# A change to a kernel

A Trainium2 kernel in Tile for eight cores. Each change is traced through the code before it is run; then its result is given, and at the end why.

## The inputs

From the reference program:

~~~python
kernel_name = 'mk_vit_tower_cls_d1_tok_img512_r4_51b2c3'
~~~

The reference program's inputs, by name, type and shape, before any split over the cores:

~~~text
x: bfloat16 [64, 3, 96, 96]
cls_tok: bfloat16 [1, 1, 128]
L0_tok_w: bfloat16 [128, 768]
L0_tok_b: bfloat16 [128]
L0_attn_Wq: bfloat16 [128, 128]
L0_attn_Wk: bfloat16 [128, 128]
L0_attn_Wv: bfloat16 [128, 128]
L0_attn_Wb: bfloat16 [8, 128]
L0_attn_mixing: bfloat16 [8, 128]
L0_attn_Wd: bfloat16 [128, 128]
L0_attn_bd: bfloat16 [128]
L0_ffn_g1: bfloat16 [128, 8]
L0_ffn_g2: bfloat16 [8, 128, 8]
L0_ffn_W1: bfloat16 [8, 8, 128, 256]
L0_ffn_b1: bfloat16 [8, 8, 256]
L0_ffn_W2: bfloat16 [8, 8, 256, 128]
L0_ffn_b2: bfloat16 [8, 8, 128]
~~~

## The kernel

This version passes the check below.

~~~python
import numpy as np
import concourse.bass as bass
import concourse.tile as tile
import ml_dtypes
from concourse import mybir
from concourse.dve_ops import TENSOR_MUL_SAT
from concourse.kernels.custom_comms.mesh import tile_mesh_allgather_device
BF = mybir.dt.bfloat16
F32 = mybir.dt.float32
F16 = mybir.dt.float16
I32 = mybir.dt.int32
ENG = mybir.EngineType
ALU = mybir.AluOpType
ACTF = mybir.ActivationFunctionType
X = mybir.AxisListType.X
L = 37
NB = 8
T = NB * L
TP = 100
NT = 3
NTOK = TP * NT
BIG = 3.0e38
LAG = 2
AHEAD = 3
SB = 16.0
def input_shard_spec():
    return {"x": (("core_a", "core_b", "hbm"), None, None, None)}
def kernel(tc: tile.TileContext, ins: dict, outs: list) -> None:
    nc = tc.nc
    out = outs[0]
    x = ins["x"]
    consts = np.zeros((128, 128), np.float32)
    consts[:, :128] = np.eye(128)
    ind = np.zeros((2, NTOK), np.float32)
    for t in range(T):
        ind[1 if t % L == 0 else 0, t] = 1.0
    consts_d = nc.inline_tensor(consts.astype(ml_dtypes.bfloat16), name="consts_tab")
    uc = np.ones((128, 3 * TP), np.float32)
    uc[:TP, :TP] = np.triu(np.ones((TP, TP)), 1) - 1000.0 * np.eye(TP)
    io = np.zeros((128, 304), np.float32)
    io[:, 0:300] = np.arange(300)[None, :] - 1000.0
    for t in range(NT):
        io[:, 300 + t] = np.arange(128) + 128 * t - 1000.0
    uc_d = nc.inline_tensor(uc.astype(ml_dtypes.bfloat16), name="uc_tab")
    io_d = nc.inline_tensor(io.astype(np.float16), name="io_tab")
    ind_d = nc.inline_tensor(ind.astype(ml_dtypes.bfloat16), name="ind_tab")
    from contextlib import ExitStack
    with ExitStack() as es:
        wp = es.enter_context(tc.sbuf_pool(name="wp", bufs=1))
        front = ExitStack()
        dp = es.enter_context(tc.tile_pool(name="dp", bufs=1, space=bass.MemoryType.DRAM))
        ph = es.enter_context(tc.psum_pool(name="ph", bufs=1))
        vp = es.enter_context(tc.sbuf_pool(name="vp", bufs=1))
        sp = front.enter_context(tc.sbuf_pool(name="sp", bufs=1))
        pp = es.enter_context(tc.psum_pool(name="pp", bufs=1))
        def bank(shape, dtype, name):
            return pp.tile(shape, dtype, name=name, tag="w", bufs=6)
        xs = sp.tile([96, 3, 768], BF, name="xs")
        xv = x.rearrange("b c (k r) w -> c b k (r w)", r=8)
        tokw = sp.tile([128, 768], BF, name="tokw")
        wqk = sp.tile([128, 2, 128], BF, name="wqk")
        wvd_in = sp.tile([128, 2, 128], BF, name="wvd_in")
        nc.scalar.dma_start(out=tokw[:], in_=ins["L0_tok_w"][:, :])
        for c in range(3):
            eng = (nc.sync, nc.scalar, nc.sync)[c]
            for b0 in range(0, 8, 8):
                eng.dma_start(out=xs[:, c, :], in_=xv[c])
        idb = wp.tile([128, 128], BF, name="idb")
        nc.gpsimd.dma_start(out=idb[:], in_=consts_d[:, :])
        bw = sp.tile([64, 2, 256], BF, name="bw")
        nc.gpsimd.dma_start(out=bw[:, 0, :], in_=ins["L0_ffn_b1"].rearrange("g e h -> (g e) h"))
        nc.gpsimd.dma_start(out=bw[:, 1, :], in_=ins["L0_ffn_W1"].rearrange("g e d h -> (g e) d h")[:, 127, :])
        mw = sp.tile([16, 128], BF, name="mw")
        nc.gpsimd.dma_start(out=mw[0:8], in_=ins["L0_attn_mixing"][:, :])
        nc.gpsimd.dma_start(out=mw[8:16], in_=ins["L0_attn_Wb"][:, :])
        indt = sp.tile([2, NTOK], BF, name="indt")
        nc.gpsimd.dma_start(out=indt[:], in_=ind_d[:, :])
        bc2 = sp.tile([2, 128], BF, name="bc2")
        nc.gpsimd.dma_start(out=bc2[0:1], in_=ins["L0_tok_b"][None, :])
        nc.gpsimd.dma_start(out=bc2[1:2], in_=ins["cls_tok"][0])
        nc.sync.dma_start(out=wqk[:, 0, :], in_=ins["L0_attn_Wq"][:, :])
        nc.sync.dma_start(out=wqk[:, 1, :], in_=ins["L0_attn_Wk"][:, :])
        nc.scalar.dma_start(out=wvd_in[:, 0, :], in_=ins["L0_attn_Wv"][:, :])
        nc.scalar.dma_start(out=wvd_in[:, 1, :], in_=ins["L0_attn_Wd"][:, :])
        bd = sp.tile([1, 128], BF, name="bd")
        nc.sync.dma_start(out=bd[:], in_=ins["L0_attn_bd"][None, :])
        gt = sp.tile([128, 72], F32, name="gt")
        gtb = sp.tile([128, 72], BF, name="gtb")
        nc.sync.dma_start(out=gtb[:, 0:8], in_=ins["L0_ffn_g1"][:, :])
        nc.sync.dma_start(out=gtb[:, 8:72].rearrange("d (g e) -> d g e", g=8), in_=ins["L0_ffn_g2"].rearrange("g d e -> d g e"))
        b2n = wp.tile([64, 128], BF, name="b2n")
        nc.sync.dma_start(out=b2n[:], in_=ins["L0_ffn_b2"].rearrange("g e h -> (g e) h"))
        uct = wp.tile([128, 3 * TP], BF, name="uct")
        nc.sync.dma_start(out=uct[:], in_=uc_d[:, :])
        iot = wp.tile([128, 304], F16, name="iot")
        nc.sync.dma_start(out=iot[:], in_=io_d[:, :])
        w1s, w2s = [], []
        for g in range(8):
            w1s.append(wp.tile([128, 8, 256], BF, name=f"w1_{g}"))
            w2s.append(wp.tile([128, 8, 2, 128], BF, name=f"w2_{g}"))
        nc.scalar.preload_act_table_set("natural_log_exp_and_others")
        ones = sp.tile([1, 128], BF, name="ones")
        nc.vector.memset(ones[:], 1.0)
        epst = sp.tile([128, 1], F32, name="epst")
        nc.vector.memset(epst[:], 1e-5)
        pT = sp.tile([128, 6, 3 * 128], BF, name="pT")
        nc.vector.memset(pT[:, :, 0:T].rearrange("p k (b l) -> p k b l", l=L)[:, :, :, 0], 0.0)
        nc.vector.memset(pT[:, :, T:], 0.0)
        onesE = sp.tile([128, 2, 2, 16], BF, name="onesE")
        nc.vector.memset(onesE[:], 0.0)
        nc.vector.memset(onesE[:, 0, 0, :], 1.0)
        nc.vector.memset(onesE[:, 1, 1, :], 1.0)
        xnT = sp.tile([128, 7 * L + 64 + 1], BF, name="xnT")
        nc.vector.memset(xnT[:, NTOK:], 0.0)
        AT = sp.tile([128, NB * 8 * L + 32], BF, name="AT")
        nc.vector.memset(AT[:, NB * 8 * L:], 0.0)
        ctxT = sp.tile([128, NTOK], BF, name="ctxT")
        nc.vector.memset(ctxT[:, T:], 0.0)
        vm = sp.tile([128, 2, 4, 4, 2, 16], BF, name="vm")
        nc.vector.memset(vm[:], 0.0)
        mine = wp.tile([128, NT, 128], BF, name="mine")
        every = wp.tile([128, 8, NT * 128], BF, name="every")
        nc.vector.memset(mine[:], 0.0)
        for g in range(2):
            nc.gpsimd.memset(w1s[g][:, 0, 0:1], 0.0)
        vrow = sp.tile([64, 256], BF, name="vrow")
        vra = sp.tile([64, 256], F32, name="vra")
        nc.gpsimd.tensor_scalar(vra[:], bw[:, 0, :], 1.0 / SB, None, op0=ALU.mult)
        nc.gpsimd.tensor_tensor(vrow[:], vra[:], bw[:, 1, :], op=ALU.subtract)
        vd = dp.tile([64, 256], BF, name="vd")
        nc.gpsimd.dma_start(out=vd[:], in_=vrow[:])
        for g in range(2, 8):
            nc.gpsimd.tensor_copy(w1s[g][0:64, 0, 0:1], vrow[:, 0:1])
        for g in range(8):
            nc.gpsimd.tensor_copy(w2s[g][0:64, 0, 0, 0:1], vrow[:, 0:1])
        def ztile(shape, dtype, name, val=0.0):
            t = wp.tile(shape, dtype, name=name)
            flat = t[:].rearrange("p " + " ".join("abc"[:len(shape) - 1]) + " -> p (" + " ".join("abc"[:len(shape) - 1]) + ")") if len(shape) > 2 else t[:]
            nc.gpsimd.memset(flat.bitcast(F32) if dtype == BF else flat, val)
            return t
        selg = ztile([128, NT, 8], BF, "selg")
        cg = ztile([128, NT, 192], BF, "cg")
        xb = ztile([128, NT, 128], BF, "xb")
        posP = ztile([128, NT, 8], F32, "posP", 5000.0)
        vbs = {}
        def load1(g):
            nc.sync.dma_start(out=w1s[g][:], in_=ins["L0_ffn_W1"][g].rearrange("e d h -> d e h"))
        def loadv(g):
            vbs[g] = vp.tile([128, 8, 256], BF, name="vb", tag="vb", bufs=3)
            nc.sync.dma_start(out=vbs[g][:], in_=vd[g * 8:(g + 1) * 8, :].partition_broadcast(128))
            nc.gpsimd.tensor_tensor(w1s[g][:], w1s[g][:], vbs[g][:], op=ALU.add)
        def load2(g):
            nc.sync.dma_start(out=w2s[g][:], in_=ins["L0_ffn_W2"][g].rearrange("e (p j) d -> p e j d", j=2))
        load1(0)
        load1(1)
        loadv(0)
        loadv(1)
        XgT = ztile([128, 8, NTOK], BF, "XgT")
        cTs = ztile([128, 8, NTOK], BF, "cTs")
        load1(2)
        load2(0)
        loadv(2)
        Ysb = ztile([128, 8, 384], BF, "Ysb")
        for g in range(3, 8):
            load1(g)
            loadv(g)
            load2(g - 2)
        load2(6)
        load2(7)
        DTb = ztile([128, 3, NT, 328], BF, "DTb")
        idf = sp.tile([128, 128], F32, name="idf")
        nid = sp.tile([100, 100], BF, name="nid")
        nc.vector.tensor_copy(idf[:], idb[:])
        nc.vector.tensor_scalar(nid[:], idb[0:100, 0:100], -1.0, None, op0=ALU.mult)
        pw = bank([128, 6, 128], BF, "pw")
        for k in range(6):
            nc.tensor.transpose(pw[:, k, :], tokw[:, k * 128:(k + 1) * 128], idb[:])
        wT = sp.tile([128, 6, 128], BF, name="wT")
        nc.scalar.copy(wT[:], pw[:])
        xr = sp.tile([96, 3, 6, 8, 16], BF, name="xr")
        for c in range(3):
            nc.vector.tensor_copy(xr[:, c], xs[:, c].rearrange("p (i w j) -> p w i j", i=8, w=6))
            pt = bank([128, 6, 96], BF, f"pt{c}")
            for w in range(6):
                nc.tensor.transpose(pt[:, w, :], xr[:, c, w].rearrange("p i j -> p (i j)"), idb[0:96, 0:96])
            ptv = pt.rearrange("p w (b k s) -> p s b k w", b=8, s=2)
            for s in range(2):
                for bh in range(2):
                    bs = slice(bh * 4, bh * 4 + 4)
                    dst = pT[:, c * 2 + s, bh * 4 * L:(bh * 4 + 4) * L].rearrange("p (b l) -> p b l", l=L)[:, :, 1:37].rearrange("p b (k w) -> p b k w", w=6)
                    if s == 0:
                        nc.vector.tensor_copy(dst, ptv[:, s, bs])
                    else:
                        nc.scalar.copy(dst, ptv[:, s, bs])
        h_ps = ph.tile([128, NT, 128], F32, name="h_ps", tag="h", bufs=1)
        first = True
        for k in range(6):
            for j in range(NT):
                nc.tensor.matmul(h_ps[:, j, :], lhsT=pT[:, k, j:384:NT], rhs=wT[:, k, :], start=first, stop=False, skip_group_check=True)
                first = False
        for j in range(NT):
            nc.tensor.matmul(h_ps[0:TP, j, :], lhsT=indt[:, j::NT], rhs=bc2[:], start=False, stop=True, skip_group_check=True)
        pm = bank([128, 16], BF, "pm")
        nc.tensor.transpose(pm[:], mw[:], idb[0:16, 0:16])
        mwT = sp.tile([128, 16], F32, name="mwT")
        nc.vector.tensor_scalar(mwT[:], pm[:], 0.25, None, op0=ALU.mult)
        wkm = sp.tile([128, 8, 128], BF, name="wkm")
        for h in range(8):
            nc.vector.tensor_scalar(wkm[:, h, :], wqk[:, 1, :], mwT[:, h:h + 1], None, op0=ALU.mult)
        M = sp.tile([128, 8, 128], BF, name="M")
        pMs = []
        for i in range(2):
            pM = bank([128, 4, 128], F32, f"pM{i}")
            nc.tensor.matmul(pM[:], lhsT=wqk[:, 0, :], rhs=wkm[:, i * 4:(i + 1) * 4, :], start=True, stop=True)
            pMs.append(pM)
        wvd = sp.tile([128, 2, 128], BF, name="wvd")
        pv = bank([128, 2, 128], BF, "pv")
        nc.tensor.transpose(pv[:, 0, :], wvd_in[:, 0, :], idb[:])
        nc.tensor.transpose(pv[:, 1, :], wvd_in[:, 1, :], idb[:])
        po = tc.keep_in_program_order
        def norm_stats(src, name, pin):
            st = wp.tile([TP, NT, 6], F32, name=name + "st")
            mv = wp.tile([TP, NT, 2], F32, name=name + "mv")
            lv = wp.tile([TP, NT], F32, name=name + "lv")
            rs = wp.tile([TP, NT], F32, name=name + "rs")
            for j in range(NT):
                pin(nc.vector.bn_stats(st[:, j, :], src[0:TP, j, :]))
                pin(nc.vector.bn_aggr(mv[:, j, :], st[:, j, :]))
            pin(nc.scalar.activation(lv[:], mv[:, :, 1], ACTF.Ln, bias=epst[0:TP, :]))
            pin(nc.scalar.activation(rs[:], lv[:], ACTF.Exp, scale=-0.5))
            return mv, rs
        xn = sp.tile([TP, NT, 128], BF, name="xn")
        mv1, rs1 = norm_stats(h_ps, "l1", lambda i: i)
        for i in range(2):
            tc.keep_in_program_order(nc.scalar.copy(M[:, i * 4:(i + 1) * 4, :], pMs[i][:]))
        tc.keep_in_program_order(nc.scalar.copy(wvd[:], pv[:]))
        for j in range(NT):
            nc.vector.tensor_scalar(xn[:, j, :], h_ps[0:TP, j, :], mv1[:, j, 0:1], rs1[:, j:j + 1], op0=ALU.subtract, op1=ALU.mult)
        pxt = bank([128, NT, TP], BF, "pxt")
        for j in range(NT):
            nc.tensor.transpose(pxt[:, j, :], xn[:, j, :], idb[0:TP, 0:TP])
        nc.vector.tensor_copy(xnT[:, 0:NTOK].rearrange("p (t j) -> p j t", j=NT), pxt[:])
        ATv = AT[:, 0:NB * 8 * L].rearrange("p (b h l) -> p b h l", b=NB, h=8)
        for h in range(8):
            pA = bank([128, T], F32, f"pA{h}")
            nc.tensor.matmul(pA[:], lhsT=M[:, h, :], rhs=xnT[:, 0:T], start=True, stop=True)
            pAv = pA.rearrange("p (b l) -> p b l", b=NB)
            if h % 2 == 0:
                nc.vector.tensor_scalar(ATv[:, :, h, :], pAv, mwT[:, 8 + h:9 + h], None, op0=ALU.add)
            else:
                nc.scalar.activation(ATv[:, :, h, :], pAv, ACTF.Identity, bias=mwT[:, 8 + h:9 + h])
        for j in range(NT):
            nc.tensor.matmul(h_ps[0:TP, j, :], lhsT=ones[:, 0:TP], rhs=bd[:], start=False, stop=False, skip_group_check=True)
        cen = sp.tile([128, 128], F32, name="cen")
        nc.vector.tensor_scalar(cen[:], idf[:], -1.0 / 128, None, op0=ALU.add)
        nc.vector.tensor_copy(gt[:], gtb[:])
        pgc = bank([128, 72], F32, "pgc")
        nc.tensor.matmul(pgc[:], lhsT=cen[:], rhs=gt[:], start=True, stop=True)
        gc = sp.tile([128, 72], F32, name="gc")
        nc.scalar.copy(gc[:], pgc[:])
        pvv = bank([128, 4, 128], F32, "pvv")
        for b in range(8):
            o = 64 * (b % 2)
            nc.tensor.matmul(pvv[o:o + 64, b // 2, :], lhsT=xnT[:, b * L:b * L + 64], rhs=wvd[:, 0, :], start=True, stop=True, tile_position=(0, o))
        mxs, PTs = [], []
        pSs, pSTs = [], []
        for i in range(4):
            pS = bank([128, 6, L], F32, f"pS{i}")
            for q in range(6):
                b, ch = 2 * i + q // 3, q % 3
                o = b * 8 * L + ch * 100
                nc.tensor.matmul(pS[:, q, :], lhsT=AT[:, o:o + 128], rhs=xnT[:, b * L:(b + 1) * L], start=True, stop=True)
            mx = sp.tile([100, 6], BF, name=f"mx{i}")
            nc.vector.tensor_reduce(mx[:], pS[0:100], axis=X, op=ALU.max)
            mxs.append(mx)
        pvw = pvv.rearrange("p i (h two c) -> p i h two c", two=2, c=16)
        nc.scalar.copy(vm[:, 0, :, :, 0, :], pvw[:, :, :, 0, :])
        nc.scalar.copy(vm[:, 1, :, :, 1, :], pvw[:, :, :, 1, :])
        pCD = [pp.tile([128, 2, 4, L], F32, name="pCD0", tag="y", bufs=1), bank([128, 2, 4, L], F32, "pCD1")]
        for i in range(4):
            pST = bank([128, 8 * L], F32, f"pST{i}")
            for u in range(2):
                b, o = 2 * i + u, 64 * u
                nc.tensor.matmul(pST[o:o + 64, :], lhsT=xnT[:, b * L:b * L + 64], rhs=AT[:, b * 8 * L:(b + 1) * 8 * L], start=True, stop=False, tile_position=(0, o), skip_group_check=True)
            for u in range(2):
                o = 64 * u
                for ch in range(3):
                    n = 100 if ch < 2 else 96
                    nc.tensor.matmul(pST[o:o + 64, ch * 100:ch * 100 + n], lhsT=mxs[i][:, u * 3 + ch:u * 3 + ch + 1].to_broadcast([100, 64]), rhs=nid[:, 0:n], start=False, stop=ch == 2, tile_position=(0, o), skip_group_check=True)
            if i % 2 == 0:
                PTs.append(sp.tile([128, 2, 8, L], BF, name=f"PT{i}"))
            nc.scalar.activation(PTs[i // 2][:, i % 2], pST.rearrange("p (h l) -> p h l", h=8), ACTF.Exp)
        def head_sums(which, i, n):
            for hq in range(4):
                for par in range(2):
                    for u in range(2):
                        o = 64 * u
                        lt = (vm[o:o + L, par, i, hq] if which == 0 else onesE[o:o + L, par]).rearrange("p a c -> p (a c)")
                        nc.tensor.matmul(pCD[u][32 * hq:32 * hq + 32, which, i:i + n, :], lhsT=lt, rhs=PTs[i // 2][o:o + L, i % 2:i % 2 + n, 2 * hq + par, :],
                                         start=par == 0, stop=par == 1, tile_position=(o, 32 * hq), skip_group_check=True)
        for i in range(0, 4, 2):
            head_sums(0, i, 1)
            head_sums(1, i, 2)
            head_sums(0, i + 1, 1)
        ctv = ctxT[:, 0:T].rearrange("p (i u l) -> p u i l", u=2, l=L)
        for u in range(2):
            rD = sp.tile([128, 4, L], F32, name=f"rD{u}")
            lD = sp.tile([128, 4, L], F32, name=f"lD{u}")
            nc.scalar.activation(lD[:], pCD[u][:, 1], ACTF.Ln)
            nc.scalar.activation(rD[:], lD[:], ACTF.Exp, scale=-1.0)
            nc.vector.tensor_tensor(ctv[:, u], pCD[u][:, 0], rD[:], op=ALU.mult)
        for j in range(NT):
            nc.tensor.matmul(h_ps[0:TP, j, :], lhsT=ctxT[:, j:NTOK:NT], rhs=wvd[:, 1, :], start=False, stop=True, skip_group_check=True)
        hS = [wp.tile([TP, 128], F32, name=f"hS{j}") for j in range(NT)]
        xfT = [wp.tile([128, TP], F32, name=f"xfT{j}") for j in range(NT)]
        pxf = [bank([128, TP], F32, f"pxf{j}") for j in range(NT)]
        for j in range(NT):
            po(nc.scalar.copy(hS[j][:], h_ps[0:TP, j, :]))
        for j in range(NT):
            po(nc.tensor.transpose(pxf[j][:], hS[j][:], idf[0:TP, 0:TP]))
        pl = bank([TP, NT, 72], F32, "pl")
        for j in range(NT):
            po((nc.scalar.copy if j == 1 else nc.vector.tensor_copy)(xfT[j][:], pxf[j][:]))
            po(nc.tensor.matmul(pl[:, j, :], lhsT=xfT[j][:], rhs=gc[:], start=True, stop=True))
        st2, mv2 = wp.tile([TP, NT, 6], F32, name="st2"), wp.tile([TP, NT, 2], F32, name="mv2")
        lv2, rs2 = wp.tile([TP, NT], F32, name="lv2"), wp.tile([TP, NT], F32, name="rs2")
        mx8 = wp.tile([TP, NT, 8], F32, name="mx8")
        def stats(j):
            po(nc.vector.bn_stats(st2[:, j, :], hS[j][:]))
            po(nc.vector.bn_aggr(mv2[:, j, :], st2[:, j, :]))
        stats(0)
        stats(1)
        for j in range(NT):
            po(nc.vector.max(mx8[:, j, :], pl[:, j, 0:8]))
        po(nc.vector.tensor_tensor(selg[0:TP], pl[:, :, 0:8], mx8[:, :, 1:2].to_broadcast([TP, NT, 8]), op=ALU.is_ge))
        stats(2)
        po(nc.scalar.activation(lv2[:], mv2[:, :, 1], ACTF.Ln, bias=epst[0:TP, :]))
        po(nc.scalar.activation(rs2[:], lv2[:], ACTF.Exp, scale=-0.5))
        plv = pl.rearrange("p j (r e) -> p j r e", e=8)
        def rt(name, R, last=8):
            return wp.tile([TP, NT, R, last] if last else [TP, NT, R], F32, name=name)
        cntI = wp.tile([1, 4, 8], I32, name="cntI")
        cntF = wp.tile([1, 3, 8], F32, name="cntF")
        ppos = bank([TP, 4, 8], F32, "ppos")
        def slots():
            po(nc.tensor.matmul(ppos[:, 0:3, :], lhsT=uct[0:TP, 0:TP], rhs=selg[0:TP], start=True, stop=False, skip_group_check=True))
            for i in range(NT):
                po(nc.tensor.matmul(ppos[:, i + 1:4, :], lhsT=uct[0:TP, TP:2 * TP], rhs=selg[0:TP, i:i + 1, :].to_broadcast([TP, 3 - i, 8]), start=False, stop=i == 2, skip_group_check=True))
        def slots_out():
            po(nc.vector.tensor_copy(posP[0:TP], ppos[:, 0:3, :]))
            po(nc.vector.tensor_scalar(cntI[:, 1], ppos[0:1, 3, :], 48.0, None, op0=ALU.max))
        slots2 = [lambda t=t: po(nc.vector.tensor_scalar(cntF[:, t], cntI[:, 1], 128.0 * (t + 1), None, op0=ALU.is_gt)) for t in range(2)] + [
            lambda: po(nc.vector.tensor_scalar(cntI[:, 2:4], cntF[:, 0:2], 124.0, 4.0, op0=ALU.mult, op1=ALU.add)),
            lambda: po(nc.vector.tensor_tensor(cntF[:, 2], cntF[:, 0], cntF[:, 1], op=ALU.add)),
            lambda: po(nc.vector.tensor_scalar(cntI[:, 0], cntF[:, 2], 128.0, 128.0, op0=ALU.mult, op1=ALU.add))]
        why = "computed as max(count, 48) with a count of at most 300, as 4 or 128, or as 128, 256 or 384"
        regs = {}
        used = {}
        def pin_new(start):
            ins = nc.cur_bb.bb.instructions
            new = [i for i in ins[start:]]
            last = {}
            for i in ins[:start]:
                last[i.engine] = i
            for i in new:
                p = last.get(i.engine)
                if p is not None:
                    tc.add_manual_dep(i, p.name, mybir.DependencyInfo(mybir.DependencyClass.NoSync, mybir.DependencyReason.DATA), reason="program order")
                last[i.engine] = i
        def load_regs(engs, row, keys, lo, hi, why):
            n = len(keys)
            start = len(nc.cur_bb.bb.instructions)
            for eng, e in engs:
                _, vals = nc.values_load_multi_w_load_instructions(cntI[0:1, row:row + n, :].rearrange("p r g -> p (r g)"), engines=[eng], min_val=lo, max_val=hi, skip_runtime_bounds_check_because=why)
                base = used.get(eng, 0)
                used[eng] = base + 8 * n
                for q in range(2 * n):
                    rs = [e.shape_register(base + q * 4 + i) for i in range(4)]
                    e.move_shape(rs, [[(1, vals[q * 4 + i])] for i in range(4)])
                    for i in range(4):
                        regs[eng, keys[q // 2], (q % 2) * 4 + i] = rs[i]
            pin_new(start)
        def rP(ap, g):
            return ap.shape_from_register(regs[ENG.PE, "n", g])
        def rA(ap, g, key="n"):
            return ap.shape_from_register(regs[ENG.Activation, key, g])
        def rV(ap, g, key="n"):
            return ap.shape_from_register(regs[ENG.DVE, key, g])
        pb = wp.tile([128, 8, NTOK], F16, name="pb")
        D = wp.tile([128, 8, NT, NTOK], BF, name="D")
        def onehot(g):
            for j in range(NT):
                po(nc.vector.tensor_scalar(rV(D[:, g, j, :], g), rV(iot[:, 0:NTOK], g), posP[:, j, g:g + 1], None, op0=ALU.is_equal))
        def dispatch(g, alloc):
            px = alloc([128, NTOK], F32, "px")
            for j in range(NT):
                po(nc.tensor.matmul(rP(px[:], g), lhsT=xb[:, j, :], rhs=rP(D[:, g, j, :], g), start=j == 0, stop=j == NT - 1))
            po(nc.scalar.activation(rA(XgT[:, g, :], g), rA(px[:], g), ACTF.Copy))
        def slot_gates(g, alloc):
            pg = alloc([128, NTOK], F32, "pg")
            for j in range(NT):
                po(nc.tensor.matmul(rP(pg[:], g), lhsT=cg[:, j, 8 * g:8 * g + 128], rhs=rP(D[:, g, j, :], g), start=j == 0, stop=j == NT - 1))
            po(nc.scalar.activation(rA(cTs[0:8, g, :], g), rA(pg[0:8, :], g), ACTF.Copy))
        def posbc_mm(g, alloc):
            pq = alloc([128, NTOK], F32, "pq")
            for j in range(NT):
                po(nc.tensor.matmul(pq[:, j * TP:NTOK], lhsT=selg[:, j, g:g + 1].to_broadcast([128, 128]), rhs=uct[:, 0:NTOK - j * TP], start=j == 0, stop=j == NT - 1, skip_group_check=True))
            return lambda: po(nc.scalar.copy(pb[:, g, :], pq[:]))
        def posbc(g, alloc):
            posbc_mm(g, alloc)()
        tt, V, A = nc.vector.tensor_tensor, nc.vector, nc.scalar
        def bc8(ap, R):
            return ap.unsqueeze(3).to_broadcast([TP, NT, R, 8])
        class Level2:
            def __init__(self, r0, r1, nm):
                self.r0, self.R = r0, r1 - r0
                R = self.R
                self.lg = plv[:, :, r0:r1, :]
                self.m1, self.m2, self.den, self.rden, self.c1 = (rt(q + nm, R, 0) for q in ("m1", "m2", "den", "rden", "c1"))
                self.lz, self.ez, self.t2, self.sel, self.cu = (rt(q + nm, R) for q in ("lz", "ez", "t2", "sel", "cu"))
            def peak(self):
                po(V.tensor_reduce(self.m1[:], self.lg, axis=X, op=ALU.max))
            def diff(self):
                po(tt(self.lz[:], self.lg, bc8(self.m1[:], self.R), op=ALU.subtract))
            def exps(self):
                for j in range(NT):
                    po(A.activation(self.ez[:, j], self.lz[:, j], ACTF.Exp, scale=rs2[:, j:j + 1]))
            def tail(self):
                R, r = self.R, self.r0 - 1
                return [
                    lambda: po(V.scalar_tensor_tensor(self.t2[:], self.lz[:], 0.0, self.ez[:], op0=ALU.is_lt, op1=ALU.mult)),
                    lambda: po(V.tensor_reduce(self.m2[:], self.t2[:], axis=X, op=ALU.max)),
                    lambda: po(tt(self.sel[:], self.ez[:], bc8(self.m2[:], R), op=ALU.is_ge)),
                    lambda: po(V.tensor_scalar(self.den[:], self.m2[:], 1.0, None, op0=ALU.add)),
                    lambda: po(tt(self.cu[:], self.sel[:], self.ez[:], op=ALU.mult)),
                    lambda: po(V.reciprocal(self.rden[:], self.den[:])),
                    lambda: po(tt(self.c1[:], w1g[:, :, r:r + R], self.rden[:], op=ALU.mult)),
                    lambda: po(tt(cg[0:TP, :, 8 * r:8 * (r + R)].rearrange("p j (g e) -> p j g e", e=8), self.cu[:], bc8(self.c1[:], R), op=ALU.mult)),
                ]
        w1g = wp.tile([TP, NT, 8], F32, name="w1g")
        lza, ezA, cuA = (wp.tile([TP, NT, 8], F32, name=q) for q in ("lza", "ezA", "cuA"))
        denA, rdenA, nmr = (wp.tile([TP, NT], F32, name=q) for q in ("denA", "rdenA", "nmr"))
        g3 = [TP, NT, 8]
        slots()
        B0, B1 = Level2(1, 3, "b"), Level2(3, 9, "c")
        B0.peak()
        po(tt(lza[:], pl[:, :, 0:8], mx8[:, :, 0:1].to_broadcast(g3), op=ALU.subtract))
        B0.diff()
        B0.exps()
        slots_out()
        po(tt(lza[:], lza[:], rs2.unsqueeze(2).to_broadcast(g3), op=ALU.mult))
        po(V.scalar_tensor_tensor(nmr[:], mv2[:, :, 0], -1.0, rs2[:], op0=ALU.mult, op1=ALU.mult))
        po(A.activation(ezA[:], lza[:], ACTF.Exp))
        for j in range(NT):
            po(A.activation(xb[0:TP, j, :], h_ps[0:TP, j, :], ACTF.Identity, scale=rs2[:, j:j + 1], bias=nmr[:, j:j + 1]))
        plS = rt("plS", 6)
        po(A.copy(plS[:], plv[:, :, 3:9, :]))
        B1.lg = plS[:]
        for j in range(NT):
            po(V.tensor_scalar(D[:, 0, j, :], iot[:, 0:NTOK], posP[:, j, 0:1], None, op0=ALU.is_equal))
        c0, c1 = posbc_mm(0, bank), posbc_mm(1, bank)
        load_regs(((ENG.PE, nc.tensor),), 1, ["n"], 4, 384, why)
        load_regs(((ENG.Activation, nc.scalar),), 1, ["n"], 4, 384, why)
        tA = [
            lambda: po(tt(cuA[:], selg[0:TP], ezA[:], op=ALU.mult)),
            lambda: po(V.tensor_reduce(denA[:], cuA[:], axis=X, op=ALU.add)),
            lambda: po(V.reciprocal(rdenA[:], denA[:])),
            lambda: po(tt(w1g[:], cuA[:], rdenA.unsqueeze(2).to_broadcast(g3), op=ALU.mult)),
        ]
        tB = B0.tail()
        def fix():
            po(V.tensor_scalar(xb[0:TP, :, 127], xb[0:TP, :, 127], SB, None, op0=ALU.add))
        for f in (slots2[0], tA[0], tB[0], slots2[1], tA[1], tB[1], tA[2], slots2[2], tB[2], tA[3], tB[3], slots2[3], tB[4], fix, tB[5], slots2[4], tB[6], tB[7]):
            f()
        dispatch(0, bank)
        c0()
        c1()
        posbc(2, bank)
        load_regs(((ENG.PE, nc.tensor),), 2, ["t1", "t2"], 4, 384, why)
        c3, c4, c5 = [posbc_mm(i, bank) for i in (3, 4, 5)]
        load_regs(((ENG.DVE, nc.vector),), 0, ["y", "n"], 4, 384, why)
        slot_gates(0, bank)
        c3()
        c4()
        c5()
        front.close()
        hp = es.enter_context(tc.sbuf_pool(name="hp", bufs=1))
        misc = side = bank
        iof = wp.tile([128, NT], F32, name="iof")
        nc.vector.tensor_copy(iof[:], iot[:, 300:303])
        Xes, hs, ys, DTs = {}, {}, {}, {}
        Yts = [wp.tile([128, NT, 128], BF, name=f"Yt{i}") for i in range(2)]
        for t in Yts:
            nc.gpsimd.memset(t.rearrange("p t d -> p (t d)").bitcast(F32), 0.0)
        def gate(k):
            g, e = k // 8, k % 8
            if e == 0:
                Xes[g] = hp.tile([128, 8, NTOK], BF, name="Xe", tag="Xe", bufs=2)
            pc = misc([128, NTOK], F32, "pc")
            po(nc.tensor.matmul(rP(pc[:], g), lhsT=idb[:, e:e + 1].to_broadcast([128, 128]), rhs=rP(cTs[:, g, :], g), start=True, stop=True))
            po(nc.vector.custom_op(TENSOR_MUL_SAT, out=rV(Xes[g][:, e, :], g), in0=rV(pc[:], g), in1=rV(XgT[:, g, :], g), s0=BIG, s1=-BIG))
        def layer1(k):
            g, e = k // 8, k % 8
            w1v = w1s[g].rearrange("d e (p j) -> d e j p", j=2)
            h = hs[k] = hp.tile([128, 2, NTOK], BF, name="h", tag="h", bufs=5)
            for j in range(2):
                z = misc([128, NTOK], F32, "z")
                po(nc.tensor.matmul(rP(z[:], g), lhsT=w1v[:, e, j, :], rhs=rP(Xes[g][:, e, :], g), start=True, stop=True))
                po(nc.scalar.activation(rA(h[:, j, :], g), rA(z[:], g), ACTF.Relu))
        def layer2(k):
            g, e = k // 8, k % 8
            if e == 0:
                ys[g] = pp.tile([128, NTOK], F32, name="yg", tag="y", bufs=1)
            h = hs.pop(k)
            for j in range(2):
                po(nc.tensor.matmul(rP(ys[g][:], g), lhsT=w2s[g][:, e, j, :], rhs=rP(h[:, j, 0:NTOK], g), start=e == 0 and j == 0, stop=e == 7 and j == 1, skip_group_check=True))
            if e == 7:
                po(nc.scalar.activation(rA(Ysb[:, g, 0:NTOK], g), rA(ys[g][:], g), ACTF.Copy))
        def onehot_t(g):
            DT = DTs[g] = DTb[:, g % 3]
            for t in range(NT):
                po(nc.vector.tensor_scalar(DT[:, t, 0:NTOK], pb[:, g, :], iof[:, t:t + 1], None, op0=ALU.is_equal))
        def flip(g):
            pY = side([128, NT, 128], BF, "pY")
            for t in range(NT):
                po(nc.tensor.transpose(pY[:, t, :], Ysb[:, g, t * 128:(t + 1) * 128], idb[:]))
            po(nc.vector.tensor_copy(rV(Yts[g % 2].rearrange("p t d -> p (t d)"), g, "y"), rV(pY.rearrange("p t d -> p (t d)"), g, "y")))
        def combine(g):
            for t in range(NT):
                for j in range(NT):
                    lhsT = DTs[g][:, t, j * TP:j * TP + 128]
                    o, r = h_ps[:, j, :], Yts[g % 2][:, t, :]
                    if t > 0:
                        rg = regs[ENG.PE, f"t{t}", g]
                        o, r = o.shape_from_register(rg), r.shape_from_register(rg)
                    po(nc.tensor.matmul(o, lhsT=lhsT, rhs=r, start=False, stop=True, skip_group_check=True))
        def bias2():
            pcT = side([64, NT, TP], BF, "pcT")
            for j in range(NT):
                po(nc.tensor.transpose(pcT[:, j, :], cg[0:TP, j, 0:64], idb[0:TP, 0:TP]))
            cT = hp.tile([64, NT, TP], BF, name="cT")
            po(nc.vector.tensor_copy(cT[:], pcT[:]))
            return cT
        def bias2b(cT):
            for j in range(NT):
                po(nc.tensor.matmul(h_ps[0:TP, j, :], lhsT=cT[:, j, :], rhs=b2n[:], start=False, stop=True, skip_group_check=True))
        cTb = {}
        def b2a():
            cTb[0] = bias2()
        sides = {}
        def at(k, f, *args):
            sides.setdefault(k, []).append(lambda: f(*args))
        tC = B1.tail()
        at(0, onehot, 1)
        at(0, B1.peak)
        at(1, B1.diff)
        at(1, dispatch, 1, side)
        at(1, B1.exps)
        at(2, slot_gates, 1, side)
        at(3, onehot, 2)
        for i in range(8):
            at(3 + i // 2, tC[i])
        at(5, dispatch, 2, side)
        at(7, onehot, 3)
        at(8, slot_gates, 2, side)
        at(12, b2a)
        at(15, lambda: bias2b(cTb[0]))
        for g in range(1, 6):
            at(8 * g + 2, dispatch, g + 2, side)
            at(8 * g + 4, slot_gates, g + 2, side)
        for g in range(4, 8):
            at(8 * (g - 3) + 5, onehot, g)
        for g, k in ((6, 20), (7, 22)):
            at(k, posbc, g, side)
        for k in range(AHEAD):
            gate(k)
        for k in range(64 + LAG + 8):
            g, e = k // 8, k % 8
            if k + AHEAD < 64:
                gate(k + AHEAD)
            if k < 64:
                layer1(k)
            for f in sides.get(k, ()):
                f()
            if e == 1 and 0 < g <= 8:
                onehot_t(g - 1)
            if e == LAG + 1 and 0 < g <= 8:
                flip(g - 1)
            if e == LAG + 3 and 0 < g <= 8:
                combine(g - 1)
            if LAG <= k < 64 + LAG:
                layer2(k - LAG)
        nc.vector.tensor_copy(mine[0:TP], h_ps[0:TP])
        tile_mesh_allgather_device(tc, every[:], mine.rearrange("p j d -> p (j d)"), "R p f -> S p R f", replica_groups=[list(range(8))])
        ov = out.rearrange("(r b) l d -> r (b l) d", r=8)
        n = T // NT
        nc.sync.dma_start(out=ov[:, 0:n * NT, :].rearrange("r (p j) d -> p r (j d)", j=NT), in_=every[0:n])
        nc.scalar.dma_start(out=ov[:, n * NT:T, :].rearrange("r (p j) d -> p r (j d)", p=1), in_=every[n:n + 1, :, 0:(T - n * NT) * 128])
~~~

## The check

Each version is built for the chip and then run in the instruction-level simulator with its race detector on. The run must end, and the outputs must be finite and agree with the reference within bounds. A version can fail by a data race, a semaphore race, a deadlock, NaN or inf, wrong values, a read of memory that it has not written, or a refusal by the build. The simulator fills memory that was never written with NaN and refuses most reads of bytes that still belong to an earlier tile. Tile gives a tile its slot at its first write; tiles of one tag take their slots in the order in which the code first writes them, while other ready work may be reordered; a deadlock over slots is found when the kernel is built. The race detector takes semaphore waits and drains, with what follows from them, as order. Queue order serves between TensorE's matmuls and transposes, except in the row-tile case below; on another engine it does not order a compute instruction's write after an earlier compute instruction's read, whatever the distance. It also counts as data races, when nothing orders them, two engines on one PSUM bank and 32-partition quadrant, reads included; two matmuls from different row tiles of one tiling mode into one bank and quadrant; and two Pool instructions in which different Q7 cores both read or both write the same 16 partitions, the cores being counted from each operand's start partition. A wait on an engine's compute instruction covers its earlier compute instructions. Most reads of SBUF or PSUM bytes last written under another tensor's name are refused, padding included.

## Change 1, to the kernel above

~~~diff
--- before.py
+++ after.py
@@ -451,16 +451,15 @@
         po(tt(lza[:], lza[:], rs2.unsqueeze(2).to_broadcast(g3), op=ALU.mult))
         po(V.scalar_tensor_tensor(nmr[:], mv2[:, :, 0], -1.0, rs2[:], op0=ALU.mult, op1=ALU.mult))
         po(A.activation(ezA[:], lza[:], ACTF.Exp))
-        for j in range(NT):
-            po(A.activation(xb[0:TP, j, :], h_ps[0:TP, j, :], ACTF.Identity, scale=rs2[:, j:j + 1], bias=nmr[:, j:j + 1]))
         plS = rt("plS", 6)
         po(A.copy(plS[:], plv[:, :, 3:9, :]))
         B1.lg = plS[:]
+        load_regs(((ENG.Activation, nc.scalar),), 1, ["n"], 4, 384, why)
+        for j in range(NT):
+            po(A.activation(xb[0:TP, j, :], h_ps[0:TP, j, :], ACTF.Identity, scale=rs2[:, j:j + 1], bias=nmr[:, j:j + 1]))
         for j in range(NT):
             po(V.tensor_scalar(D[:, 0, j, :], iot[:, 0:NTOK], posP[:, j, 0:1], None, op0=ALU.is_equal))
-        c0, c1 = posbc_mm(0, bank), posbc_mm(1, bank)
-        load_regs(((ENG.PE, nc.tensor),), 1, ["n"], 4, 384, why)
-        load_regs(((ENG.Activation, nc.scalar),), 1, ["n"], 4, 384, why)
+        cps = [posbc_mm(0, lambda sh, dt, nm: pp.tile(sh, dt, name=nm, tag="y", bufs=1))] + [posbc_mm(i, bank) for i in range(1, 5)]
         tA = [
             lambda: po(tt(cuA[:], selg[0:TP], ezA[:], op=ALU.mult)),
             lambda: po(V.tensor_reduce(denA[:], cuA[:], axis=X, op=ALU.add)),
@@ -472,17 +471,16 @@
             po(V.tensor_scalar(xb[0:TP, :, 127], xb[0:TP, :, 127], SB, None, op0=ALU.add))
         for f in (slots2[0], tA[0], tB[0], slots2[1], tA[1], tB[1], tA[2], slots2[2], tB[2], tA[3], tB[3], slots2[3], tB[4], fix, tB[5], slots2[4], tB[6], tB[7]):
             f()
+        load_regs(((ENG.PE, nc.tensor),), 1, ["n", "t1", "t2"], 4, 384, why)
+        cps[0]()
         dispatch(0, bank)
-        c0()
-        c1()
-        posbc(2, bank)
-        load_regs(((ENG.PE, nc.tensor),), 2, ["t1", "t2"], 4, 384, why)
-        c3, c4, c5 = [posbc_mm(i, bank) for i in (3, 4, 5)]
+        cps[1]()
+        cps[2]()
+        cps.append(posbc_mm(5, bank))
         load_regs(((ENG.DVE, nc.vector),), 0, ["y", "n"], 4, 384, why)
         slot_gates(0, bank)
-        c3()
-        c4()
-        c5()
+        for c in cps[3:]:
+            c()
         front.close()
         hp = es.enter_context(tc.sbuf_pool(name="hp", bufs=1))
         misc = side = bank
~~~

### Trace

1. The diff, in order.
- Hunk 1a: the three `xb[0:TP, j, :]` activations move below `plS` on ACT. They read `h_ps` (tag "h"), `rs2` and `nmr`.
- Hunk 1b: the ACT `load_regs` (row 1, key "n") moves above them, so it now precedes the `D[:, 0, j, :]` writes and the `slots2` list.
- Hunk 1c: `c0, c1` become `cps[0..4]`. Element 0 takes its PSUM tile from tag "y" (bufs=1), elements 1 to 4 from tag "w" (bufs=6).
- Hunk 1d: the PE load of row 1 alone, placed before the list, disappears.
- Hunk 2a: one PE `load_regs` of rows 1 to 3 with keys "n", "t1", "t2" follows the list. `cps[0]()` comes before `dispatch(0, bank)`, and `cps[1]`, `cps[2]` after it.
- Hunk 2b: `posbc_mm(5, bank)` is appended; the copies of `cps[3:]` follow `slot_gates(0, bank)`.

2. ACT order in hunk 1. It is now `ezA`, `plS`, register loads, three `xb`, then the copy of pq0. `plS` reads `plv[:, :, 3:9, :]`, columns 24 to 71 of `pl`, all written by the three `pl` matmuls. `B1.lg = plS[:]` is still set before `B1.peak`, which runs at side 0. Is `nmr` or `rs2` written late? Both are produced above the hunk, `nmr` by `scalar_tensor_tensor` on DVE, and Tile supplies the semaphore. `xb` keeps its only later writer, `fix`, which comes in the list and adds SB to column 127 after the activations; that dependency is unchanged.

3. The early ACT load. It reads `cntI[0:1, 1:2, :]`, 8 values. Their writer is `slots_out`: `cntI[:, 1]` = max(count, 48), traced before `lza` is multiplied. `ezA`, earlier on ACT, already depends on DVE work after `slots_out`, so ACT is not blocked on anything new. Later list entries write `cntI[:, 2:4]` and `cntI[:, 0]`, different bytes from row 1, so the moved read crosses no write of its own bytes. `used[ACT]` goes from 0 to 8 as before. The first consumer is the `px` copy through `rA`, traced later. The three `xb` activations in between carry static shapes, so no register value is consumed by them.

4. The merged PE load. `n = 3`, so the view is `cntI[0:1, 1:4, :]`, 24 contiguous int32. Loop of `q` from 0 to 5: q=0 gives key "n", groups 0 to 3; q=1 "n", 4 to 7; q=2 "t1", 0 to 3; q=5 "t2", 4 to 7 from vals[20..23]. Row 2 is t1 and row 3 is t2, as `slots2[2]` writes `cntI[:, 2:4]` from `cntF[:, 0:2]`. The earlier two loads used bases 0 and 8 for 8 and 16 shape registers; the new one uses base 0 for 24, the same set. Is row 2 or 3 read unwritten? `slots2[2]` is run in the list above, so the write precedes it. Bounds: 48 to 300 for row 1, 4 or 128 for rows 2 and 3; all within 4 to 384. The Trainium skill does not give a count of sequencer registers; 24 values loaded in one go instead of 16 is the one quantity that grows, and the printed lines show no limit on it.

5. Does the PE load stall something it needs? PE's preceding work is the matmuls of pq0 to pq4. The load waits for DVE `slots2[2]`, which needs only `cntF`, `cntI` and `ppos`. The other list entries need ACT results `ezA` and `ez`, made earlier, and `fix` needs `xb` from `h_ps`. None needs a later PE instruction. No cycle here.

6. Tag "y". First writes in order: `pCD0`, pq of group 0, then `ys[0]` at `layer2(0)`. pq0 is [128, 300] fp32, 1200 bytes, inside one 2 KiB bank. It waits for the last `pCD0` reader, the `ctv[:, 0]` multiply, which precedes the final `h_ps` matmuls and thus `hS`. pq0 is released by `cps[0]()`, an ACT copy ahead of the `px` copy. `ys[0]` is written at k=2 of the main loop, when that copy is far behind in program order. No hold on "y" by a later reader exists, since the `pb` copy is pq0's only reader.

7. Tag "w", six slots. Order of first writes: pxf0-2, `pl`, `ppos`, pq1, pq2, pq3, pq4, px, pq5, pg. The pxf tiles are freed by the `xfT` copies, which feed `pl`. With `pl` and `ppos` still held, pq1 to pq4 make exactly six. px needs a seventh, so `pl` or `ppos` must end: the last readers of `pl` are the `lza` subtraction, `B0.diff` and the `plS` copy; the last of `ppos` is `slots_out`. All precede px on DVE and ACT without depending on px. After both end, px and pq5 fill six: pq1-4, px, pq5.

8. pg is the next claim. It needs one of px, pq1 or pq2 released. ACT order after the list is pq0 copy, px copy, pq1 copy, pq2 copy, pg copy, then pq3 to pq5. The releases all precede the pg copy on ACT, and the px copy waits only on px matmuls, earlier on PE than pg. Then the first `pc` and `z` tiles of the main loop take slots freed by the pg copy and the rest; ACT reaches them without PE. A cycle would need an ACT instruction waiting on PE past the blocked matmul, and none does.

9. Coverage and lambdas. `cps` holds indices 0 to 4, then 5 appended; calls are 0, 1, 2 and the slice 3, 4, 5. So `pb[:, 0:6]` is written once each and groups 6 and 7 come from sides at 20 and 22, before `onehot_t(6)` at k=57. Each closure binds its own `pq` and `g`. `alloc([128, NTOK], F32, "pq")` matches the lambda's three parameters. For pq, j=0 covers columns 0 to 299 with start, j=1 columns 100 to 299, j=2 200 to 299, so the copy reads only written columns.

10. PSUM banks and engines. pq0 sits alone in the "y" bank; the `xb` reads of `h_ps` on ACT have no PE writer nearby, the next being `bias2b`. The DVE load of keys "y" and "n" still follows `slots2[4]`, which writes row 0. All new accesses are ACT or PE on PSUM, which the Trainium skill permits, with fp32 matmul output and a bf16 operand pair as in the other pq tiles.

11. Weighing. Slots, registers and row order all resolve to earlier work. The riskiest new access is pq0 in the single "y" slot between `pCD0` and `ys[0]`; `cps[0]()` ahead of `dispatch(0, bank)` closes it. A residue remains over the 24-value register load, whose limit no printed line states. The forecast is that the check passes.

Verdict before the run: it passes the check (chance of passing: 83 in 100).

### Result

The version passed the check.

## Why change 1 passed

A near version read memory that it had not written, or went out of bounds:

~~~text
concourse.bass_interp.WorkerFailure: Worker process crashed during simulation: 1 (exit code 1), 2 (exit code 1), 3 (exit code 1), 4 (exit code 1), 5 (exit code 1), 6 (exit code 1), 7 (exit code 1), 8 (exit code 1)
Worker 1 raised RuntimeError: Attempt to read data for sbuf tensor cntI_656 (id: 101) accessed memory that's partially uninitialized
(The other workers' errors are in this exception's `raised`, and on stderr.)
~~~

From that version to this one:

~~~diff
--- before.py
+++ after.py
@@ -461,5 +461,4 @@
             po(V.tensor_scalar(D[:, 0, j, :], iot[:, 0:NTOK], posP[:, j, 0:1], None, op0=ALU.is_equal))
         cps = [posbc_mm(0, lambda sh, dt, nm: pp.tile(sh, dt, name=nm, tag="y", bufs=1))] + [posbc_mm(i, bank) for i in range(1, 5)]
-        load_regs(((ENG.PE, nc.tensor),), 1, ["n", "t1", "t2"], 4, 384, why)
         tA = [
             lambda: po(tt(cuA[:], selg[0:TP], ezA[:], op=ALU.mult)),
@@ -473,4 +472,5 @@
         for f in (slots2[0], tA[0], tB[0], slots2[1], tA[1], tB[1], tA[2], slots2[2], tB[2], tA[3], tB[3], slots2[3], tB[4], fix, tB[5], slots2[4], tB[6], tB[7]):
             f()
+        load_regs(((ENG.PE, nc.tensor),), 1, ["n", "t1", "t2"], 4, 384, why)
         cps[0]()
         dispatch(0, bank)
~~~

The place most easily broken is the merged PE register load. `load_regs(((ENG.PE, nc.tensor),), 1, ["n", "t1", "t2"], 4, 384, why)` reads `cntI[0:1, 1:4, :]`, so besides row 1, written by `slots_out()`, it needs rows 2 and 3. Their only writer is `slots2[2]`, which writes `cntI[:, 2:4]` and runs inside the `for f in (...)` list. Here the load stands after that list, so Tile sees the write first and makes PE wait for it.

The near version differs only in the load's place: before `tA`, hence before the list. A read traced ahead of its only writer has no producer to wait for, and the simulator stopped on `cntI_656`, in its own words "partially uninitialized". Row 1 was written and rows 2 and 3 were not, which fits the word. The rule comes from the message and the code's trace order.

The moved ACT load stays before the list safely, because it takes row 1 alone and stands after `slots_out()`.

The second risk, the six "w" slots, does not bite: with pq of group 0 in tag "y", pq1 to pq4 plus `pl` and `ppos` fill the six, and the last readers of `pl` and `ppos` come before px in program order and do not depend on it.

On a chip. No chip run of this version is shown, and a pass in the simulator leaves that open.

The trace in hindsight. Step 4 decided it: it asked whether rows 2 and 3 are read unwritten and closed that with `slots2[2]` in the list above, exactly what the near version lacks. Step 3 did the same for the ACT load. Step 5 says "None needs a later PE instruction", which agrees with the code. Step 8 is false in "ACT reaches them without PE": the first `z` copies and the pg copy on ACT wait for PE matmuls; the truth is that they wait only for PE work not behind the blocked tile. Step 10 is false in naming `bias2b` as the next PE writer of `h_ps`: `combine(0)` writes it at k=13, two steps before `bias2b` at k=15; both come long after the `xb` reads, so the conclusion stands. The result settles the doubt of steps 4 and 11 over 24 register values in one load: the build accepted it.

To carry over. When register loads of several rows are merged into one, check that the merged load stands, in program order, after the writer of every row it spans, not just of the first.
